# A change to a kernel

A Trainium2 kernel in Tile for eight cores. Each change is traced through the code before it is run; then its result is given, and at the end why.

## The inputs

From the reference program:

~~~python
kernel_name = 'mk_adaln_ffn_d1_seqx_r2_1dd338'
~~~

The reference program's inputs, by name, type and shape, before any split over the cores:

~~~text
x: bfloat16 [4, 1024, 512]
cond_512: bfloat16 [4, 256]
L0_cond_W: bfloat16 [1536, 512]
L0_cond_b: bfloat16 [512]
L0_ffn_w1: bfloat16 [2048, 512]
L0_ffn_b1: bfloat16 [2048]
L0_ffn_w2: bfloat16 [512, 2048]
L0_ffn_b2: bfloat16 [512]
~~~

## The kernel

This version passes the check below.

~~~python
import concourse.bass as bass
import concourse.tile as tile
from concourse import mybir
from concourse.libnrt import (
    PhysicalAddress,
    get_dma_mask_from_physical,
    logical_to_physical_core_id,
)
ALL = ("core_a", "core_b", "hbm")
BF = mybir.dt.bfloat16
HF = mybir.dt.float16
F32 = mybir.dt.float32
I32 = mybir.dt.int32
OP = mybir.AluOpType
ACTF = mybir.ActivationFunctionType
AX = mybir.AxisListType
EPS = 1e-8
MAG16 = 1536.0
OFF = 1024.0
MAG32 = 12582912.0
LAST = 320
CHUNKS = [(0, 0, 512), (1, 0, 256), (1, 256, 512), (2, 0, 256), (2, 256, 512), (3, 0, 256), (3, 256, 512)]
def input_shard_spec():
    return {
        "x": (("core_a", "core_b"), "hbm", None),
        "L0_cond_b": (ALL,),
        "L0_ffn_w1": (ALL, None),
        "L0_ffn_b1": (ALL,),
        "L0_ffn_w2": (ALL, None),
        "L0_ffn_b2": (ALL,),
    }
def kernel(tc, ins, outs):
    nc = tc.nc
    x, cond, W, cb = ins["x"], ins["cond_512"], ins["L0_cond_W"], ins["L0_cond_b"]
    w1, b1, w2, b2 = ins["L0_ffn_w1"], ins["L0_ffn_b1"], ins["L0_ffn_w2"], ins["L0_ffn_b2"]
    out = outs[0]
    V, A, G, T, S = nc.vector, nc.scalar, nc.gpsimd, nc.tensor, nc.sync
    with (
        tc.sbuf_pool(name="sb", bufs=1) as sb,
        tc.psum_pool(name="acc", bufs=4) as pacc,
        tc.psum_pool(name="pt", bufs=2) as ppt,
        tc.psum_pool(name="pm", bufs=2) as ppm,
        tc.manual_schedule(),
    ):
        def st(shape, dt, name):
            return sb.tile(shape, dt, name=name)
        xn = st([128, 4, 512], BF, "xn")
        wn1 = st([128, 2, 512], BF, "wn1")
        W0 = st([128, 4, 512], BF, "W0")
        W12 = st([128, 8, 64], BF, "W12")
        wn2 = st([128, 1024], BF, "wn2")
        cnd = st([4, 256], BF, "cnd")
        cbs = st([1, 64], BF, "cbs")
        b1c = st([128, 2], BF, "b1c")
        b2c = st([64, 1], BF, "b2c")
        xs = st([128, 4], F32, "xs")
        xsall = st([128, 8, 4], F32, "xsall")
        cs = st([64, 8], F32, "cs")
        call = st([64, 8, 8], F32, "call")
        m1 = st([128, 1], F32, "m1")
        m1all = st([128, 8], F32, "m1all")
        m2 = st([128, 2], F32, "m2")
        m2all = st([128, 8, 2], F32, "m2all")
        W1N = (256, 262, 518)
        w1m = [st([128, n], HF, f"w1m{i}") for i, n in enumerate(W1N)]
        w1all = [st([128, 8, n], HF, f"w1all{i}") for i, n in enumerate(W1N)]
        w2m = st([128, 1408], HF, "w2m")
        w2all = st([128, 8, 1408], HF, "w2all")
        land = [st([128, 8, b - a], BF, f"land{i}") for i, (t, a, b) in enumerate(CHUNKS)]
        m1r = m1all[:].rearrange("p (r f) -> p r f", f=1)
        m2r = m2all[:]
        xv = x.rearrange("o (t p) d -> p (o t) d", p=128)
        Wv = W.rearrange("(k p) o -> p k o", p=128)
        wv = w1.rearrange("(j p) d -> p j d", p=128)
        S.dma_start(out=xn[:, 0:2, :], in_=xv[:, 0:2, :])
        A.dma_start(out=xn[:, 2:4, :], in_=xv[:, 2:4, :])
        S.dma_start(out=W0[:, 0:2, :], in_=Wv[:, 0:2, :])
        A.dma_start(out=wn1[:, 0, :], in_=wv[:, 0, :])
        pid_s = S.partition_id()
        A.dma_start(out=W0[:, 2:4, :], in_=Wv[:, 2:4, :])
        A.dma_start(out=cnd[:], in_=cond[:, :])
        S.dma_start(out=W12[:], in_=Wv[:, 4:12, bass.ds(pid_s * 64, 64)])
        S.dma_start(out=cbs[:], in_=cb.rearrange("(o d) -> o d", o=1))
        S.dma_start(out=b1c[:], in_=b1.rearrange("(j p) -> p j", p=128))
        S.dma_start(out=b2c[:], in_=b2.rearrange("(d o) -> d o", o=1))
        S.dma_start(out=wn1[:, 1, :], in_=wv[:, 1, :])
        for hh in range(2):
            S.dma_start(
                out=wn2[64 * hh : 64 * hh + 64, :], in_=w2[:, 1024 * hh : 1024 * hh + 1024]
            )
        id32 = st([128, 128], F32, "id32")
        G.memset(id32[:], 0.0)
        G.affine_select(
            out=id32[:], in_=id32[:], compare_op=OP.not_equal, fill=1.0, base=0,
            pattern=[[-1, 128]], channel_multiplier=1,
        )
        dz = st([128, 512], BF, "dz")
        V.memset(dz[:], 0.0)
        onesb = st([1, 8], BF, "onesb")
        V.memset(onesb[:, 0:4], 1.0)
        V.memset(onesb[:, 4:8], 0.0)
        offc = st([128, 1], F32, "offc")
        V.memset(offc[:], OFF)
        moff = st([128, 1], F32, "moff")
        V.memset(moff[:], -MAG16)
        actw = st([128, 1], F32, "actw")
        A.activation(actw[:], offc[:], ACTF.Relu)
        pid_v = V.partition_id()
        idb = st([128, 128], BF, "idb")
        V.tensor_copy(idb[:], id32[:])
        idh = st([128, 128], HF, "idh")
        V.tensor_copy(idh[:], id32[:])
        ones = st([128, 128], F32, "ones")
        G.memset(ones[:], 1.0)
        d2 = st([128, 3, 64], F32, "d2")
        G.memset(d2[64:128, 1:3, :], 0.0)
        idst = st([128, 64], F32, "idst")
        G.tensor_tensor(idst[:], id32[:, 0:64], id32[:, 64:128], op=OP.add)
        def warm(n):
            p = ppt.tile([128, 512], F32, name="pd", tag="pt")
            for _ in range(n):
                T.matmul(p[:], dz[:, 0:128], dz[:], start=True, stop=True)
        with tc.collective(
            replica_groups=[list(range(8))],
            sems=15,
            shared_outs=[xsall[:], call[:], m1r, m2r, w2all[:]]
            + [w[:] for w in w1all]
            + [l[:] for l in land],
        ) as cc:
            sx, sc_, sm1, sm2, sw2 = cc.sems[:5]
            sw1 = cc.sems[5:8]
            sg = cc.sems[8:15]
            def send(dst, src, sem, acq, pattern="R p f -> S p R f"):
                n = cc.remote_dma_broadcast_einops(dst, src, remote_sem=sem, repeat=pattern)
                cc.wait_inc(sem, n, acquire=[acq])
            warm(5)
            xT = st([128, 4, 512], BF, "xT")
            pT = [
                pool.tile([128, 512], BF, name="pxT", tag=tag)
                for pool, tag in ((ppt, "pt"), (ppt, "pt"), (ppm, "pm"), (pacc, "acc"))
            ]
            for t, k in [(t, k) for t in (0, 1) for k in range(4)] + [
                (t, k) for k in range(4) for t in (2, 3)
            ]:
                T.transpose(
                    pT[k][:, t * 128 : t * 128 + 128], xn[:, t, k * 128 : k * 128 + 128], idb[:]
                )
            def xevac(k):
                if k % 2:
                    A.activation(xT[:, k, :], pT[k][:], ACTF.Identity, accum_out=xs[:, k : k + 1])
                else:
                    V.tensor_scalar(
                        xT[:, k, :], pT[k][:], 0.0, 0.0, op0=OP.add, op1=OP.add,
                        accum_out=xs[:, k : k + 1],
                    )
            iw1 = st([128, 2], F32, "iw1")
            am1 = st([128, 2], F32, "am1")
            wq1 = st([128, 2, 512], HF, "wq1")
            wc1 = st([128, 2, 512], HF, "wc1")
            ks1 = st([128, 2], F32, "ks1")
            ew1 = [w1m[1 + j][:, n : n + 6].bitcast(F32) for j, n in ((0, 256), (1, 512))]
            def w1_max(j):
                c = slice(j, j + 1)
                V.tensor_reduce(
                    am1[:, c], wn1[:, j, :], axis=AX.X, op=OP.max, apply_absolute_value=True
                )
            def w1_scale(j):
                c = slice(j, j + 1)
                V.tensor_scalar(ew1[j][:, 0:1], am1[:, c], EPS, 1.0 / 127.0, op0=OP.max, op1=OP.mult)
                V.reciprocal(iw1[:, c], ew1[j][:, 0:1])
            def w1_quant(j):
                c = slice(j, j + 1)
                V.tensor_scalar(
                    wq1[:, j, :], wn1[:, j, :], iw1[:, c], MAG16, op0=OP.mult, op1=OP.add
                )
            def w1_sum(j):
                c = slice(j, j + 1)
                V.tensor_scalar(
                    wc1[:, j, :], wq1[:, j, :], -MAG16, 0.0, op0=OP.add, op1=OP.add,
                    accum_out=ks1[:, c],
                )
            def w1_extra(j):
                c = slice(j, j + 1)
                V.tensor_tensor(ew1[j][:, 2:3], b1c[:, c], iw1[:, c], op=OP.mult)
                V.tensor_scalar(ew1[j][:, 1:2], ks1[:, c], OFF, None, op0=OP.mult)
            W1K = ((0, (0, 1)), (0, (2, 3)), (1, (0, 1, 2, 3)))
            pw1 = {}
            def w1_xpose(i):
                j, ks = W1K[i]
                pw1[i] = ppt.tile([128, len(ks), 128], HF, name="pw1", tag="pt")
                for n, k in enumerate(ks):
                    T.transpose(pw1[i][:, n, :], wq1[:, j, k * 128 : k * 128 + 128], idh[:])
            def w1_evac(i):
                A.activation(
                    w1m[i][:, 0 : 128 * len(W1K[i][1])], pw1[i][:].rearrange("p k f -> p (k f)"),
                    ACTF.Identity, bias=moff[:],
                )
            def w1_trigger(i):
                send(w1all[i][:].bitcast(I32), w1m[i][:].bitcast(I32), sw1[i], w1all[i][:])
            for k in range(4):
                xevac(k)
            send(xsall[:], xs[:], sx, xsall[:])
            w1_max(0)
            w1_scale(0)
            w1_quant(0)
            mn = st([128, 4, 4], F32, "mn")
            mhl = st([128, 4, 8], BF, "mhl")
            xv2 = xsall[:].rearrange("p (b h) k -> p h b k", h=2)
            mk = mn[:].rearrange("p b k -> p k b")
            V.tensor_tensor(mn[:], xv2[:, 0], xv2[:, 1], op=OP.add)
            w1_sum(0)
            V.tensor_scalar(mhl[:, :, 0:4], mk, 1.0 / 1024.0, None, op0=OP.mult)
            w1_extra(0)
            V.scalar_tensor_tensor(
                mhl[:, :, 4:8], mk, 1.0 / 1024.0, mhl[:, :, 0:4], op0=OP.mult, op1=OP.subtract
            )
            pA = [pacc.tile([128, 512], F32, name="pA", tag="acc") for _ in range(4)]
            rm1 = st([128, 5], F32, "rm1")
            def mmA(o, ks):
                for k in ks:
                    T.matmul(
                        pA[o][:], W0[:, k, o * 128 : o * 128 + 128], xT[:, k, :],
                        start=k == 0, stop=k == 3,
                    )
            mmA(0, (0, 1))
            mmA(1, (0, 1))
            mmA(0, (2, 3))
            pc = ppm.tile([128, 2, 4], BF, name="pc", tag="pm")
            for k in range(2):
                T.transpose(pc[:, k, :], cnd[:, k * 128 : k * 128 + 128], idb[0:4, 0:4])
            hid = st([128, 2, 4], BF, "hid")
            A.copy(hid[:], pc[:])
            mmA(1, (2, 3))
            V.reduce_max(rm1[:, 0:1], pA[0][:], axis=AX.X)
            pcs = ppm.tile([64, 8], F32, name="pcs", tag="pm")
            T.matmul(pcs[:], cbs[:], onesb[:], start=True, stop=False)
            for k in range(4):
                T.matmul(pcs[:, 0:4], W12[:, 4 + k, :], hid[:, k % 2, :], start=False, stop=False)
            for k in range(4):
                T.matmul(pcs[:], W12[:, k, :], mhl[:, k, :], start=False, stop=k == 3)
            A.copy(cs[:], pcs[:])
            send(call[:], cs[:], sc_, call[:])
            w1_xpose(0)
            w1_evac(0)
            w1_trigger(0)
            mmA(2, range(4))
            V.reduce_max(rm1[:, 1:2], pA[1][:], axis=AX.X)
            pA3 = [pA[3], ppm.tile([128, 512], F32, name="pA3", tag="pm")]
            cuts3 = ((0, LAST), (LAST, 512))
            for i, (a, b) in enumerate(cuts3):
                for k in range(4):
                    T.matmul(
                        pA3[i][:, 0 : b - a], W0[:, k, 384:512], xT[:, k, a:b],
                        start=k == 0, stop=k == 3,
                    )
            warm(1)
            w1_xpose(1)
            warm(1)
            ccol = st([128, 5], F32, "ccol")
            cv = call[:].rearrange("p (o h) b -> p h o b", h=2)
            for hh in range(2):
                V.tensor_tensor(
                    ccol[64 * hh : 64 * hh + 64, 0:4].rearrange("p (o u) -> p o u", u=1),
                    cv[:, hh, :, bass.ds(pid_v // 2, 1)],
                    cv[:, hh, :, bass.ds(pid_v // 2 + 4, 1)],
                    op=OP.add,
                )
            V.reduce_max(rm1[:, 2:3], pA[2][:], axis=AX.X)
            V.tensor_copy(ccol[:, 4:5], ccol[:, 3:4])
            for i, (a, b) in enumerate(cuts3):
                V.reduce_max(rm1[:, 3 + i : 4 + i], pA3[i][:, 0 : b - a], axis=AX.X)
            hm1 = st([128, 5], F32, "hm1")
            v1 = st([128, 1], F32, "v1")
            V.tensor_tensor_reduce(
                out=hm1[:], in0=rm1[:], in1=ccol[:], scale=1.0, scalar=0.0,
                op0=OP.add, op1=OP.max, accum_out=v1[:],
            )
            w1_max(1)
            pmx = ppm.tile([128, 128], F32, name="pmx", tag="pm")
            T.transpose(pmx[:], v1[:].to_broadcast([128, 128]), id32[:])
            V.reduce_max(m1[:], pmx[:], axis=AX.X)
            send(m1r, m1[:], sm1, m1all[:])
            r = st([128, 4, 512], F32, "r")
            for o in range(3):
                A.activation(r[:, o, :], pA[o][:], ACTF.Relu, bias=ccol[:, o : o + 1])
                if o == 1:
                    w1_evac(1)
            for i, (a, b) in enumerate(cuts3):
                A.activation(
                    r[:, 3, a:b], pA3[i][:, 0 : b - a], ACTF.Relu, bias=ccol[:, 3:4]
                )
            w1_trigger(1)
            w1_scale(1)
            w1_quant(1)
            warm(4)
            w1_xpose(2)
            warm(1)
            def scale_of(s_out, inv_out, every, name):
                tmp = st([128, every.free_size()], F32, name)
                V.tensor_scalar(
                    tmp[:], every, 1.0 / 255.0, EPS / 255.0, op0=OP.mult, op1=OP.max,
                    accum_out=s_out,
                )
                V.reciprocal(inv_out, s_out)
            inv_in = st([128, 1], F32, "inv_in")
            s_in = st([128, 1], F32, "s_in")
            scale_of(s_in[:], inv_in[:], m1all[:], "m1s")
            rq = st([128, 4, 512], HF, "rq")
            A.activation(rq[:, 1, :], r[:, 1, :], ACTF.Identity, bias=offc[:], scale=inv_in[:])
            w1_evac(2)
            HALVES = ((0, 256), (256, 512))
            for o, a, b in [(0, *HALVES[0]), (0, *HALVES[1]), (2, 0, 512), (3, 0, 512)]:
                V.tensor_scalar(
                    rq[:, o, a:b], r[:, o, a:b], inv_in[:], OFF, op0=OP.mult, op1=OP.add
                )
            sc1 = st([128, 16], F32, "sc1")
            rb1 = st([128, 16], F32, "rb1")
            rk1 = st([128, 16], F32, "rk1")
            bi1 = st([128, 16], F32, "bi1")
            hm2 = st([128, 8], F32, "hm2")
            rm2 = st([128, 3], F32, "rm2")
            h = st([128, 16, 512], F32, "h")
            def coef(j):
                n = W1N[1 + j] - 6
                e = w1all[1 + j][:, :, n : n + 6].bitcast(F32)
                c = slice(8 * j, 8 * j + 8)
                V.tensor_scalar(sc1[:, c], e[:, :, 0], s_in[:], None, op0=OP.mult)
                V.tensor_scalar(rb1[:, c], e[:, :, 2], inv_in[:], MAG32, op0=OP.mult, op1=OP.add)
                V.scalar_tensor_tensor(
                    rk1[:, c], rb1[:, c], -MAG32, e[:, :, 1], op0=OP.add, op1=OP.subtract
                )
                V.tensor_tensor(bi1[:, c], rk1[:, c], sc1[:, c], op=OP.mult)
            p1 = {}
            def mm1(s, k, lo=0, hi=512):
                j, R = divmod(s, 8)
                if k == 0:
                    pool, tag = (pacc, "acc") if s % 5 != 4 else (ppt, "pt")
                    if s < 2 and lo:
                        pool, tag = ppm, "pm"
                    p1[s, lo] = pool.tile([128, hi - lo], F32, name="p1", tag=tag)
                i, c = (2, k) if j else divmod(k, 2)
                T.matmul(
                    p1[s, lo][:], w1all[i][:, R, c * 128 : c * 128 + 128], rq[:, k, lo:hi],
                    start=k == 0, stop=k == 3,
                )
            def evac1(s, lo=0, hi=512):
                A.activation(
                    h[:, s, lo:hi], p1[s, lo][:], ACTF.Relu, bias=bi1[:, s : s + 1],
                    scale=sc1[:, s : s + 1],
                )
            def tile1(s):
                for k in range(4):
                    mm1(s, k)
                evac1(s)
            def hmax(i, lo, hi):
                V.reduce_max(
                    hm2[:, i : i + 1], h[:, lo:hi, :].rearrange("p s t -> p (s t)"), axis=AX.X
                )
            am2 = st([128, 1], F32, "am2")
            am2b = st([64, 1], F32, "am2b")
            s2c = st([128, 1], F32, "s2c")
            iw2 = st([128, 1], F32, "iw2")
            bw2c = st([64, 1], F32, "bw2c")
            k2c = st([128, 1], F32, "k2c")
            k2m = st([128, 1], F32, "k2m")
            wq2 = st([128, 1024], HF, "wq2")
            wc2 = st([128, 1024], HF, "wc2")
            def w2_max():
                V.tensor_reduce(am2[:], wn2[:], axis=AX.X, op=OP.max, apply_absolute_value=True)
                V.tensor_copy(am2b[:], am2[64:128, :])
            def w2_scale():
                V.tensor_scalar(am2b[:], am2b[:], am2[0:64, :], EPS, op0=OP.max, op1=OP.max)
                for hh in range(2):
                    V.tensor_scalar(
                        s2c[64 * hh : 64 * hh + 64, :], am2b[:], 1.0 / 127.0, None, op0=OP.mult
                    )
                V.reciprocal(iw2[:], s2c[:])
                G.tensor_scalar(wq2[:], wn2[:], iw2[:], MAG16, op0=OP.mult, op1=OP.add)
            def w2_sum():
                V.tensor_scalar(
                    wc2[:], wq2[:], -MAG16, 0.0, op0=OP.add, op1=OP.add, accum_out=k2c[:]
                )
                V.tensor_tensor(bw2c[:], b2c[:], iw2[0:64, :], op=OP.mult)
                V.tensor_scalar(k2m[:], k2c[:], OFF, None, op0=OP.mult)
                G.tensor_scalar(d2[:, 0, :], idst[:], k2m[:], 0.0, op0=OP.mult, op1=OP.add)
                for i, c in ((1, s2c), (2, bw2c)):
                    G.tensor_scalar(
                        d2[0:64, i, :], id32[0:64, 0:64], c[0:64, :], 0.0, op0=OP.mult, op1=OP.add
                    )
            def w2_xpose():
                pw2 = ppt.tile([128, 8, 128], HF, name="pw2", tag="pt")
                for c in range(8):
                    T.transpose(pw2[:, c, :], wq2[:, c * 128 : c * 128 + 128], idh[:])
                for c in (0, 4):
                    A.activation(
                        w2m[:, c * 128 : c * 128 + 512],
                        pw2[:, c : c + 4, :].rearrange("p c f -> p (c f)"),
                        ACTF.Identity, bias=moff[:],
                    )
            def w2_send():
                pr2 = ppm.tile([128, 192], F32, name="pr2", tag="pm")
                T.matmul(
                    pr2[:], ones[:], d2[:].rearrange("p i d -> p (i d)"), start=True, stop=True
                )
                A.copy(w2m[:, 1024:1408].bitcast(F32), pr2[:])
                send(w2all[:].bitcast(I32), w2m[:].bitcast(I32), sw2, w2all[:])
            coef(0)
            for k in range(4):
                for a, b in HALVES:
                    for s in (0, 1):
                        mm1(s, k, a, b)
            for s in (0, 1):
                for a, b in HALVES:
                    evac1(s, a, b)
            w1_sum(1)
            w1_extra(1)
            w1_trigger(2)
            w2_max()
            w2_scale()
            tile1(2)
            hmax(0, 0, 2)
            tile1(3)
            tile1(4)
            w2_sum()
            tile1(5)
            w2_xpose()
            for k in range(4):
                mm1(6, k)
            w2_send()
            evac1(6)
            coef(1)
            hmax(1, 2, 4)
            hmax(2, 4, 6)
            tile1(7)
            tile1(8)
            hmax(3, 6, 8)
            tile1(9)
            tile1(10)
            hmax(4, 8, 10)
            tile1(11)
            tile1(12)
            hmax(5, 10, 12)
            v2 = st([128, 2], F32, "v2")
            v2p = st([128, 1], F32, "v2p")
            pmy = [ppm.tile([128, 128], F32, name="pmy", tag="pm") for _ in range(2)]
            for i in range(2):
                T.matmul(
                    pmy[i][:], bi1[:, 14 + i : 15 + i].to_broadcast([128, 128]), id32[:],
                    is_transpose=True, start=True, stop=False,
                )
            tile1(13)
            hmax(6, 12, 13)
            for k in range(4):
                mm1(14, k)
            hmax(7, 13, 14)
            V.reduce_max(v2p[:], hm2[:], axis=AX.X)
            V.reduce_max(rm2[:, 0:1], p1[14, 0][:], axis=AX.X)
            evac1(14)
            for a, b in ((0, LAST), (LAST, 512)):
                for k in range(4):
                    mm1(15, k, a, b)
            zb = st([128, 1], F32, "zb")
            V.tensor_tensor(zb[:], v2p[:], bi1[:, 14:15], op=OP.subtract)
            V.reduce_max(rm2[:, 1:2], p1[15, 0][:], axis=AX.X)
            V.reduce_max(rm2[:, 2:3], p1[15, LAST][:], axis=AX.X)
            V.scalar_tensor_tensor(
                v2[:, 0:1], rm2[:, 0:1], sc1[:, 14:15], zb[:], op0=OP.mult, op1=OP.max
            )
            V.scalar_tensor_tensor(
                v2[:, 1:2], rm2[:, 2:3], rm2[:, 1:2], sc1[:, 15:16], op0=OP.max, op1=OP.mult
            )
            for a, b in ((0, LAST), (LAST, 512)):
                evac1(15, a, b)
            warm(2)
            for i in range(2):
                T.matmul(
                    pmy[i][:], v2[:, i : i + 1].to_broadcast([128, 128]), id32[:],
                    is_transpose=True, start=False, stop=True,
                )
                V.reduce_max(m2[:, i : i + 1], pmy[i][:], axis=AX.X)
            send(m2r, m2[:], sm2, m2all[:])
            warm(6)
            e2 = w2all[:, :, 1024:1408].bitcast(F32)
            km2 = st([128, 8, 64], F32, "km2")
            rb2 = st([128, 8, 64], F32, "rb2")
            xb = st([128, 4, 512], F32, "xb")
            G.tensor_scalar(km2[:], e2[:, :, 0:64], MAG32, 1.0, op0=OP.add, op1=OP.mult)
            inv_h = st([128, 1], F32, "inv_h")
            s_h = st([128, 1], F32, "s_h")
            scale_of(s_h[:], inv_h[:], m2all[:].rearrange("p r f -> p (r f)"), "m2s")
            hq = st([128, 4, 16, 128], HF, "hq")
            def quant(t, cuts):
                lo = 0
                for eng, hi in cuts:
                    src = h[:, lo:hi, t * 128 : t * 128 + 128]
                    dst = hq[:, t, lo:hi, :]
                    if eng is A:
                        A.activation(dst, src, ACTF.Identity, bias=offc[:], scale=inv_h[:])
                    else:
                        V.tensor_scalar(dst, src, inv_h[:], OFF, op0=OP.mult, op1=OP.add)
                    lo = hi
            quant(0, [(V, 1), (V, 2), (A, 4), (V, 6), (A, 9), (V, 12), (A, 14), (V, 16)])
            Sr = st([128, 8, 64], F32, "Sr")
            Sf = Sr[:].rearrange("p a b -> p (a b)")
            V.tensor_scalar(Sr[:], e2[:, :, 64:128], s_h[:], None, op0=OP.mult)
            G.tensor_scalar(rb2[:], e2[:, :, 128:192], inv_h[:], MAG32, op0=OP.mult, op1=OP.add)
            G.tensor_tensor(rb2[:], rb2[:], km2[:], op=OP.subtract)
            G.tensor_tensor(rb2[:], rb2[:], Sr[:], op=OP.mult)
            for t in range(4):
                G.tensor_tensor(
                    xb[:, t, :], xn[:, t, :], rb2[:].rearrange("p a b -> p (a b)"), op=OP.add
                )
            ov = out.rearrange("b (h t p) d -> t p (b h) d", h=2, t=4, p=128)
            def pieces(i):
                n = CHUNKS[i][2] - CHUNKS[i][1]
                cuts = {0: (0, 256, n), 5: (0, 128, n), 6: (0, 128, 192, n)}.get(i, (0, n))
                return list(zip(cuts, cuts[1:]))
            o = []
            for i, (t, a, b) in enumerate(CHUNKS):
                if a == 0 and t < 3:
                    quant(t + 1, [(V, 4), (A, 8), (V, 12), (A, 16)])
                y = st([128, b - a], F32, f"y{i}")
                if a == 0:
                    ot = st([128, 512], BF, f"o{t}")
                o.append(ot[:, a:b])
                for lo, hi in pieces(i):
                    p = pacc.tile([128, hi - lo], F32, name="p2", tag="acc")
                    for s in range(16):
                        j, R = divmod(s, 8)
                        hh, c = divmod(2 * R + j, 8)
                        c0 = c * 128 + hh * 64
                        T.matmul(
                            p[:], hq[:, t, s, :],
                            w2all[:, (a + lo) // 64 : (a + hi) // 64, c0 : c0 + 64],
                            start=s == 0, stop=s == 15,
                        )
                    V.tensor_tensor(y[:, lo:hi], p[:], Sf[:, a + lo : a + hi], op=OP.mult)
                    V.tensor_tensor(
                        o[i][:, lo:hi], y[:, lo:hi], xb[:, t, a + lo : a + hi], op=OP.add
                    )
                if t == 3:
                    A.dma_start(out=ov[t, :, 0, a:b], in_=o[i][:])
                elif b == 512:
                    A.dma_start(out=ov[t, :, 0, :], in_=ot[:])
            for arm in tc.SwitchCoreId([mybir.EngineType.Pool, mybir.EngineType.SP], n=256):
                me = arm.logical % 8
                root = logical_to_physical_core_id(
                    arm.logical - me, arm.node_id_4, trn_type="TRN2"
                )
                phys = arm.pa.phys
                if me == 0:
                    total = 0
                    for q in range(1, 8):
                        ph = logical_to_physical_core_id(
                            arm.logical + q, arm.node_id_4, trn_type="TRN2"
                        )
                        total += bin(get_dma_mask_from_physical(ph, root)).count("1")
                    def rest(i):
                        t, a, b = CHUNKS[i]
                        cc.wait_inc(sg[i], total * len(pieces(i)), acquire=[land[i][:]])
                        S.dma_start(out=ov[t, :, 1:8, a:b], in_=land[i][:, 1:8, :])
                    cc.wait_entry_barrier(synchronizes=[l[:] for l in land])
                    for i in range(len(CHUNKS)):
                        rest(i)
                else:
                    pa = PhysicalAddress.from_phys(root, node_id=arm.node_id_4)
                    for i in range(len(CHUNKS)):
                        for lo, hi in pieces(i):
                            cc.remote_dma(
                                land[i][:, me, lo:hi], o[i][:, lo:hi], remote_sem=sg[i],
                                pid=pa.pnc, routing_id=pa.rid,
                                dma_engine_mask=get_dma_mask_from_physical(phys, root),
                            )
~~~

## The check

Each version is built for the chip and then run in the instruction-level simulator with its race detector on. The run must end, and the outputs must be finite and agree with the reference within bounds. A version can fail by a data race, a semaphore race, a deadlock, NaN or inf, wrong values, a read of memory that it has not written, or a refusal by the build. The simulator fills memory that was never written with NaN and refuses most reads of bytes that still belong to an earlier tile. Tile gives a tile its slot at its first write; tiles of one tag take their slots in the order in which the code first writes them, while other ready work may be reordered; a deadlock over slots is found when the kernel is built. The race detector takes semaphore waits and drains, with what follows from them, as order. Queue order serves between TensorE's matmuls and transposes, except in the row-tile case below; on another engine it does not order a compute instruction's write after an earlier compute instruction's read, whatever the distance. It also counts as data races, when nothing orders them, two engines on one PSUM bank and 32-partition quadrant, reads included; two matmuls from different row tiles of one tiling mode into one bank and quadrant; and two Pool instructions in which different Q7 cores both read or both write the same 16 partitions, the cores being counted from each operand's start partition. A wait on an engine's compute instruction covers its earlier compute instructions. Most reads of SBUF or PSUM bytes last written under another tensor's name are refused, padding included.

## Change 1, to the kernel above

~~~diff
--- before.py
+++ after.py
@@ -72,8 +72,8 @@
         xv = x.rearrange("o (t p) d -> p (o t) d", p=128)
         Wv = W.rearrange("(k p) o -> p k o", p=128)
         wv = w1.rearrange("(j p) d -> p j d", p=128)
-        S.dma_start(out=xn[:, 0:2, :], in_=xv[:, 0:2, :])
-        A.dma_start(out=xn[:, 2:4, :], in_=xv[:, 2:4, :])
+        for t in range(4):
+            (A if t % 2 else S).dma_start(out=xn[:, t, :], in_=xv[:, t, :])
         S.dma_start(out=W0[:, 0:2, :], in_=Wv[:, 0:2, :])
         A.dma_start(out=wn1[:, 0, :], in_=wv[:, 0, :])
         pid_s = S.partition_id()
@@ -110,12 +110,6 @@
         V.tensor_copy(idb[:], id32[:])
         idh = st([128, 128], HF, "idh")
         V.tensor_copy(idh[:], id32[:])
-        ones = st([128, 128], F32, "ones")
-        G.memset(ones[:], 1.0)
-        d2 = st([128, 3, 64], F32, "d2")
-        G.memset(d2[64:128, 1:3, :], 0.0)
-        idst = st([128, 64], F32, "idst")
-        G.tensor_tensor(idst[:], id32[:, 0:64], id32[:, 64:128], op=OP.add)
         def warm(n):
             p = ppt.tile([128, 512], F32, name="pd", tag="pt")
             for _ in range(n):
@@ -139,9 +133,7 @@
                 pool.tile([128, 512], BF, name="pxT", tag=tag)
                 for pool, tag in ((ppt, "pt"), (ppt, "pt"), (ppm, "pm"), (pacc, "acc"))
             ]
-            for t, k in [(t, k) for t in (0, 1) for k in range(4)] + [
-                (t, k) for k in range(4) for t in (2, 3)
-            ]:
+            for t, k in [(t, k) for t in range(4) for k in range(4)]:
                 T.transpose(
                     pT[k][:, t * 128 : t * 128 + 128], xn[:, t, k * 128 : k * 128 + 128], idb[:]
                 )
@@ -318,7 +310,6 @@
             rk1 = st([128, 16], F32, "rk1")
             bi1 = st([128, 16], F32, "bi1")
             hm2 = st([128, 8], F32, "hm2")
-            rm2 = st([128, 3], F32, "rm2")
             h = st([128, 16, 512], F32, "h")
             def coef(j):
                 n = W1N[1 + j] - 6
@@ -382,11 +373,6 @@
                 )
                 V.tensor_tensor(bw2c[:], b2c[:], iw2[0:64, :], op=OP.mult)
                 V.tensor_scalar(k2m[:], k2c[:], OFF, None, op0=OP.mult)
-                G.tensor_scalar(d2[:, 0, :], idst[:], k2m[:], 0.0, op0=OP.mult, op1=OP.add)
-                for i, c in ((1, s2c), (2, bw2c)):
-                    G.tensor_scalar(
-                        d2[0:64, i, :], id32[0:64, 0:64], c[0:64, :], 0.0, op0=OP.mult, op1=OP.add
-                    )
             def w2_xpose():
                 pw2 = ppt.tile([128, 8, 128], HF, name="pw2", tag="pt")
                 for c in range(8):
@@ -399,9 +385,11 @@
                     )
             def w2_send():
                 pr2 = ppm.tile([128, 192], F32, name="pr2", tag="pm")
-                T.matmul(
-                    pr2[:], ones[:], d2[:].rearrange("p i d -> p (i d)"), start=True, stop=True
-                )
+                for i, c, lo, hi in ((1, s2c, 0, 64), (2, bw2c, 0, 64), (0, k2m, 0, 64), (0, k2m, 64, 128)):
+                    T.matmul(
+                        pr2[:, 64 * i : 64 * i + 64], c[lo:hi, :].to_broadcast([64, 128]),
+                        id32[lo:hi, lo:hi], is_transpose=True, start=lo == 0, stop=i > 0 or lo > 0,
+                    )
                 A.copy(w2m[:, 1024:1408].bitcast(F32), pr2[:])
                 send(w2all[:].bitcast(I32), w2m[:].bitcast(I32), sw2, w2all[:])
             coef(0)
@@ -442,17 +430,15 @@
             hmax(5, 10, 12)
             v2 = st([128, 2], F32, "v2")
             v2p = st([128, 1], F32, "v2p")
-            pmy = [ppm.tile([128, 128], F32, name="pmy", tag="pm") for _ in range(2)]
-            for i in range(2):
-                T.matmul(
-                    pmy[i][:], bi1[:, 14 + i : 15 + i].to_broadcast([128, 128]), id32[:],
-                    is_transpose=True, start=True, stop=False,
-                )
             tile1(13)
             hmax(6, 12, 13)
+            rm2 = st([128, 4], F32, "rm2")
+            V.reduce_max(rm2[:, 3:4], p1[13, 0][:], axis=AX.X)
+            V.tensor_scalar(
+                hm2[:, 7:8], rm2[:, 3:4], sc1[:, 13:14], bi1[:, 13:14], op0=OP.mult, op1=OP.add
+            )
             for k in range(4):
                 mm1(14, k)
-            hmax(7, 13, 14)
             V.reduce_max(v2p[:], hm2[:], axis=AX.X)
             V.reduce_max(rm2[:, 0:1], p1[14, 0][:], axis=AX.X)
             evac1(14)
@@ -471,7 +457,13 @@
             )
             for a, b in ((0, LAST), (LAST, 512)):
                 evac1(15, a, b)
-            warm(2)
+            pmy = [ppm.tile([128, 128], F32, name="pmy", tag="pm") for _ in range(2)]
+            for i in range(2):
+                T.matmul(
+                    pmy[i][:], bi1[:, 14 + i : 15 + i].to_broadcast([128, 128]), id32[:],
+                    is_transpose=True, start=True, stop=False,
+                )
+            warm(1)
             for i in range(2):
                 T.matmul(
                     pmy[i][:], v2[:, i : i + 1].to_broadcast([128, 128]), id32[:],
~~~

### Trace

1. Hunks in order.
 - `xn` load: two DMAs become four, one per `t`, alternating S and A.
 - `ones`, `d2`, `idst` and their Pool writes are gone.
 - x transposes run t-major over the same four `pT` banks.
 - `rm2` moves down and grows from 3 to 4 columns.
 - `w2_sum` loses three Pool writes of `d2`.
 - `w2_send` replaces one K=128 matmul by four K=64 transposes into `pr2` (tag "pm").
 - `pmy` allocation and its bias transposes move from before `tile1(13)` to after `evac1(15)`. `hmax(7, 13, 14)` becomes a `reduce_max` of `p1[13, 0]` plus a `tensor_scalar` into `hm2[:, 7:8]`. `warm(2)` becomes `warm(1)`.

2. x load. Trips: t=0 on S, t=1 on A, t=2 on S, t=3 on A. Each writes `xn[:, t, :]`, and together they write all of 0..3. The readers are `T.transpose(... xn[:, t, ...])` and the later Pool add into `xb`. Tile tracks these accesses and adds the semaphores, so each transpose waits for its own quarter. Nothing is left unwritten.

3. Transposes. Old order: t 0,1 over k, then k over t 2,3. New order: (0,0),(0,1),…,(3,3). Each writes bf16 columns `t*128..t*128+128` of `pT[k]`. A 2-byte transpose never accumulates, and 128 is an even run on a 4-byte start, so each element lands at its own address. The input partitions are 0..127 every time, hence a single row tile. First writes of `pT[0..3]` keep the order k=0,1,2,3, so slots are unchanged. Closed by the full 128-partition operands.

4. Removed Pool tiles. Is `ones`, `d2` or `idst` still read anywhere? `onesb` is another tile. The only reader of `d2` and `ones` was the old `w2_send` matmul, and `idst` fed only `d2`. All are removed together. `id32` is still written by memset and `affine_select`.

5. `w2_send`, operands. The tuples, in order:
 - (1, s2c, 0, 64): out `pr2[:, 64:128]`, start True, stop True.
 - (2, bw2c, 0, 64): out `pr2[:, 128:192]`, start True, stop True.
 - (0, k2m, 0, 64): out `pr2[:, 0:64]`, start True, stop False.
 - (0, k2m, 64, 128): out `pr2[:, 0:64]`, start False, stop True.
 The stationary operand is [64,128], the identity `id32[lo:hi, lo:hi]` is [64,64], and the output is [128,64] fp32. Shapes and dtypes agree. `id32[64:128, 64:128]` is again an identity and starts at the same partition as `k2m[64:128]`. `bw2c` has exactly 64 partitions, and all three columns are written in `w2_scale` or `w2_sum`.

6. `w2_send`, flags. Does a later start destroy earlier columns? Per the Trainium skill's PSUM page, `first_mm` clears only bits, over the bank and the written quadrants, and leaves data. Columns 64:192 are finished groups, so their data survives. The third instruction clears the bits and overwrites 0:64, setting its bits; the fourth, with start False, adds. The result is k2m[d] + k2m[64+d] in column d, which is what `idst` times `k2m` summed over partitions gave. Column block 1 gives s2c[d], block 2 gives bw2c[d]. Arithmetic is therefore right if the writes happen one after another.

7. `w2_send`, row tiles. Are they one after another? The first three contract over partitions 0..63, the fourth over 64..127. With K=64 these are row tiles 0 and 64 of one tiling mode (64 rows by 128 columns). `pr2[:, ...]` spans output partitions 0..127, so both write all four quadrants. `pr2` is [128,192] fp32, 768 bytes per partition, one bank. The third and fourth even write the same 64 columns.

8. What orders the fourth after the third? Both are TensorE instructions, and the code puts nothing between them: no semaphore wait, no other engine's product. The fourth's inputs are `k2m` and `id32`. `k2m` was already needed by the third, so the fourth adds no new wait that could follow from the third's completion. Tile supplies queue order alone between two TensorE instructions, and the check states that this order does not serve across row tiles. The Trainium skill's PSUM page says different row tiles may not access one bank at the same time, that software must synchronize them, and that overlap raises `PSUM_COLLISION` or gives silently wrong sums. The question stays open with no closing line: this pair is unordered.

9. Comparison with mixed shapes elsewhere. `pcs` takes a K=1 matmul, from `cbs`, then K=128 ones. These are different tiling modes, outside the stated clause of "different row tiles of one tiling mode". The removed matmul used `ones` with K=128, a single row tile. So the new pair is a different case, not one the earlier code already contained.

10. Column 13 maximum. `p1[13, 0]` is from "acc" (13 % 5 = 3), filled by four matmuls and read by `evac1(13)` on A, then by V. Same-bank accesses of two engines are serialized by Tile. `rm2[:, 3:4]` is written, then multiplied by `sc1[:, 13:14]` and added to `bi1[:, 13:14]`, two fp32 pointer scalars. `coef(1)` wrote columns 8..15 earlier. With positive scale, relu of that value is the old maximum; the unclipped value can be negative, but other `hm2` columns are ≥ 0, so `v2p` is unchanged. `hm2` 0..7 are all written.

11. Slots. "acc" first writes near the end: 10, 11, 12, 13, then (15,0) and (15,320). The former waits for 10's slot and the latter for 11's, both already evacuated. Tile 14 uses "pt". The two "pm" slots are last held by `p1[1,256]` and `pr2`, released by `evac1` and `A.copy` before `pmy`. No circular wait.

12. Moved `pmy`. Start=True, stop=False over bi1[14], bi1[15], each in its own bank, then `v2` accumulates with start False. `warm(1)` writes a "pt" bank and clears bits only there. All use K=128. The sum is the same.

13. Weighing. The x load, the transposes, the column-13 maximum and the `pmy` move all close. The K=64 pair in `w2_send` does not: rows 0..63 and 64..127, same bank, same quadrants, no wait, on every schedule. The build has no visible ground to refuse it, and the values would be right in serial execution. The forecast is that the race detector reports a PSUM data race on `pr2`.

Verdict before the run: it fails with a data race (chance of passing: 5 in 100).

### Result

The version failed with a data race.

~~~text
concourse.bass_interp.WorkerRaceCondition: Worker process crashed during simulation: 1 (exit code 1), 2 (exit code 1), 3 (exit code 1), 4 (exit code 1), 5 (exit code 1), 6 (exit code 1), 7 (exit code 1), 8 (exit code 1)
Worker 1 raised bass_rust.PsumBankConflict: PSUM bank conflict (core 0): PE WRITE(pr2_442) and the earlier PE WRITE(pr2_442) both use PSUM bank 6, partitions 0-31, and nothing orders them: the earlier instruction is PE instruction #226 and engine PE is only synchronized with PE instructions through #167. PSUM collision: two Tensor Engine matmuls from different row tiles (stationary operands at SBUF partitions 0 and 64, tiling mode 64x128) write the same PSUM bank quadrant (partitions 0-127 and 0-127) without ordering. The PE array runs different row tiles of one tiling mode concurrently; on tr [cut]
Prior Instruction I-445 :  PE Matmult wait:S[DVE_88]>=56 out=[dt.float32@pr2_442_set:[[192, 128], [1, 64]]] in=[dt.float32@id32_157_set:[[128, 64], [1, 64]], dt.float32@k2m_355_set:[[1, 64], [0, 128]]] start_tensor_calc=True stop_tensor_calc=False is_transpose=True tile_size=(64, 128) tile_position=(0, 0)  layer=timed_kernel
Current Instruction I-446 :  PE Matmult out=[dt.float32@pr2_442_set:[[192, 128], [1, 64]]] in=[dt.float32@id32_157_set+8256:[[128, 64], [1, 64]], dt.float32@k2m_355_set+64:[[1, 64], [0, 128]]] start_tensor_calc=False stop_tensor_calc=True is_transpose=True tile_size=(64, 128) tile_position=(64, 0)  update:S[PE_88]+=8 layer=timed_kernel
Prior Instruction Traceback:
File "kernel.py", line 417, in kernel
w2_send()
File "kernel.py", line 389, in w2_send
T.matmul(
F
~~~

## Trying a fix

Steps 7 and 8 found this fault: instructions I-445 and I-446 are the two `k2m` transposes into `pr2`, at tile positions (0, 0) and (64, 0). Both halves must reach one row tile; adding them on VectorE first leaves a single transpose from partitions 0 to 63.

~~~diff
--- before.py
+++ after.py
@@ -354,5 +354,5 @@
             bw2c = st([64, 1], F32, "bw2c")
             k2c = st([128, 1], F32, "k2c")
-            k2m = st([128, 1], F32, "k2m")
+            k2m = st([64, 1], F32, "k2m")
             wq2 = st([128, 1024], HF, "wq2")
             wc2 = st([128, 1024], HF, "wc2")
@@ -373,5 +373,6 @@
                 )
                 V.tensor_tensor(bw2c[:], b2c[:], iw2[0:64, :], op=OP.mult)
-                V.tensor_scalar(k2m[:], k2c[:], OFF, None, op0=OP.mult)
+                V.tensor_copy(k2m[:], k2c[64:128, :])
+                V.tensor_scalar(k2m[:], k2m[:], k2c[0:64, :], OFF, op0=OP.add, op1=OP.mult)
             def w2_xpose():
                 pw2 = ppt.tile([128, 8, 128], HF, name="pw2", tag="pt")
@@ -386,8 +387,8 @@
             def w2_send():
                 pr2 = ppm.tile([128, 192], F32, name="pr2", tag="pm")
-                for i, c, lo, hi in ((1, s2c, 0, 64), (2, bw2c, 0, 64), (0, k2m, 0, 64), (0, k2m, 64, 128)):
+                for i, c in ((1, s2c), (2, bw2c), (0, k2m)):
                     T.matmul(
-                        pr2[:, 64 * i : 64 * i + 64], c[lo:hi, :].to_broadcast([64, 128]),
-                        id32[lo:hi, lo:hi], is_transpose=True, start=lo == 0, stop=i > 0 or lo > 0,
+                        pr2[:, 64 * i : 64 * i + 64], c[0:64, :].to_broadcast([64, 128]),
+                        id32[0:64, 0:64], is_transpose=True, start=True, stop=True,
                     )
                 A.copy(w2m[:, 1024:1408].bitcast(F32), pr2[:])
~~~

All three transposes now start at partition 0, so queue order serves. Their columns are disjoint, and a later start clears bits but keeps data. The sum is over integers, so adding before the multiplication by `OFF` gives the same value. The copy from partitions 64 to 127 follows the form of `am2b`. The remaining risk is a second fault in the later, not yet simulated part, such as the moved `pmy` or the column-13 maximum; steps 10 to 12 argue against it. Chance of passing: 88 in 100.

The patched version passed the check.

The pass confirms that three transposes from partitions 0 to 63 into disjoint columns of `pr2` need no order beyond TensorE's queue, and that the sum on VectorE gives values within bounds; the patched version was not run on a chip. The patch cures the fault and adds no wait between transposes. Bringing both halves to one row tile was not the only way: a real wait between the two `k2m` transposes, or a PSUM bank for each of them, would also meet the rule. It gives up the fourth transpose, which added the halves in PSUM, for one more VectorE instruction. The rest of the change stays.

## Why change 1 failed

The rule is in the check and in the Trainium skill's PSUM page: different row tiles of one tiling mode may not write one bank and quadrant at the same time, and software must order them. Before the change, one K=128 matmul of `ones` and `d2` filled `pr2`. A chip is at risk too: that page reports error 1004 at 4 or more fp32 columns per matmul, and each of the two had 64.

The trace in hindsight. The forecast of the trace was right. Steps 7 and 8 decided it: row tiles 0 and 64 of one mode, one bank, no wait between them.

Step 11 holds on a recount: by `s % 5 != 4`, tile 14 goes to "pt", and 10, 11, 12, 13 fill the four "acc" slots, so (15,0) follows 10 and (15,320) follows 11.

Steps 10 to 12 are supported by the patched version, which keeps those lines and passed.

To carry over. When TensorE instructions that contract over different partition ranges write one PSUM bank and quadrant, in the same columns or not, check each stationary operand's start partition: two row tiles of one mode need a real wait or an explicit drain between them, or separate banks, since TensorE queue order does not serve.
